# Layer 1, scalar engine: placement and gating of the next image's first four chunk loads in the last row slot

A Trainium2 kernel in raw Bass, reviewed for correctness before it was run.

## The reference

~~~python
import numpy as np
import jax
import jax.numpy as jnp
def _softmax(x, axis=-1):
    return jax.nn.softmax(x, axis=axis)
def _gelu(x):
    return jax.nn.gelu(x, approximate=True)
def _silu(x):
    return jax.nn.silu(x)
def _sigmoid(x):
    return jax.nn.sigmoid(x)
def _layernorm(x, axis=-1, eps=1e-5):
    m = jnp.mean(x, axis=axis, keepdims=True)
    v = jnp.var(x, axis=axis, keepdims=True)
    return (x - m) / jnp.sqrt(v + eps)
def _scatter_add(tgt, idx, src, axis=0):
    return tgt.at[idx].add(src)
def _segment_sum(src, seg, n):
    return jax.ops.segment_sum(src, seg, n)
kernel_name = 'mk_conv_preact_d2_conv_nchw192_122339'
def setup_inputs(seed: int = 0):
    np.random.seed(seed)
    _w = jnp.asarray
    def _rec_inputs():
        import jax
        import jax.numpy as jnp
        _gk = jax.random.key(seed)
        x = -0.001003 + 1 * jax.random.normal(jax.random.fold_in(_gk, 1), (2, 192, 64, 64), jnp.float32)
        return x
    x = _rec_inputs()
    def _L0_conv_setup():
        import jax, jax.numpy as jnp
        import numpy as np
        from jax import lax
        DIM = 192
        HEADS = 4
        EPS = 1e-12
        def _l2norm(t, axis):
            n = jnp.sqrt(jnp.sum(t * t, axis=axis, keepdims=True))
            return t / jnp.maximum(n, EPS)
        key = jax.random.key(seed)
        ks = jax.random.split(key, 8)
        b, c, h, w = (2, DIM, 64, 64)
        x = jax.random.normal(ks[0], (b, c, h, w), dtype=jnp.float32)
        w_qkv = jax.random.normal(ks[1], (3 * c, c), dtype=jnp.float32) * 0.05
        b_qkv = jax.random.normal(ks[2], (3 * c,), dtype=jnp.float32) * 0.05
        w_dw = jax.random.normal(ks[3], (3 * c, 1, 3, 3), dtype=jnp.float32) * 0.05
        b_dw = jax.random.normal(ks[4], (3 * c,), dtype=jnp.float32) * 0.05
        w_proj = jax.random.normal(ks[5], (c, c), dtype=jnp.float32) * 0.05
        b_proj = jax.random.normal(ks[6], (c,), dtype=jnp.float32) * 0.05
        temperature = jnp.ones((HEADS, 1, 1), dtype=jnp.float32)
        return {'x': x, 'w_qkv': w_qkv, 'b_qkv': b_qkv, 'w_dw': w_dw, 'b_dw': b_dw, 'w_proj': w_proj, 'b_proj': b_proj, 'temperature': temperature}
    _L0_conv_all = _L0_conv_setup()
    _L0_conv_in = {k: v for k, v in _L0_conv_all.items() if k in ('w_qkv', 'b_qkv', 'w_dw', 'b_dw', 'w_proj', 'b_proj', 'temperature', )}
    del _L0_conv_all
    def _L1_conv_setup():
        import jax, jax.numpy as jnp
        import numpy as np
        B, C, H, W = (16, 192, 48, 48)
        EPS = 1e-05
        key = jax.random.key(seed)
        ks = jax.random.split(key, 5)
        dim = C
        x = jax.random.normal(ks[0], (B, C, H, W), dtype=jnp.float32)
        ln_w = jnp.ones((dim,), dtype=jnp.float32)
        ln_b = jnp.zeros((dim,), dtype=jnp.float32)
        s = 1.0 / np.sqrt(dim)
        Wq = jax.random.uniform(ks[1], (dim, dim), jnp.float32, -s, s)
        Wk = jax.random.uniform(ks[2], (dim, dim), jnp.float32, -s, s)
        Wv = jax.random.uniform(ks[3], (dim, dim), jnp.float32, -s, s)
        w1 = jnp.ones((1,), dtype=jnp.float32)
        w2 = jnp.ones((1,), dtype=jnp.float32)
        return {'x': x, 'ln_w': ln_w, 'ln_b': ln_b, 'Wq': Wq, 'Wk': Wk, 'Wv': Wv, 'w1': w1, 'w2': w2}
    _L1_conv_all = _L1_conv_setup()
    _L1_conv_in = {k: v for k, v in _L1_conv_all.items() if k in ('ln_w', 'ln_b', 'Wq', 'Wk', 'Wv', 'w1', 'w2', )}
    del _L1_conv_all
    return {
        "x": x,
        "L0_conv_w_qkv": _L0_conv_in["w_qkv"],
        "L0_conv_b_qkv": _L0_conv_in["b_qkv"],
        "L0_conv_w_dw": _L0_conv_in["w_dw"],
        "L0_conv_b_dw": _L0_conv_in["b_dw"],
        "L0_conv_w_proj": _L0_conv_in["w_proj"],
        "L0_conv_b_proj": _L0_conv_in["b_proj"],
        "L0_conv_temperature": _L0_conv_in["temperature"],
        "L1_conv_ln_w": _L1_conv_in["ln_w"],
        "L1_conv_ln_b": _L1_conv_in["ln_b"],
        "L1_conv_Wq": _L1_conv_in["Wq"],
        "L1_conv_Wk": _L1_conv_in["Wk"],
        "L1_conv_Wv": _L1_conv_in["Wv"],
        "L1_conv_w1": _L1_conv_in["w1"],
        "L1_conv_w2": _L1_conv_in["w2"],
    }
def reference(x, L0_conv_w_qkv, L0_conv_b_qkv, L0_conv_w_dw, L0_conv_b_dw, L0_conv_w_proj, L0_conv_b_proj, L0_conv_temperature, L1_conv_ln_w, L1_conv_ln_b, L1_conv_Wq, L1_conv_Wk, L1_conv_Wv, L1_conv_w1, L1_conv_w2):
    import jax
    import jax.numpy as jnp
    def _L0_conv_ref(x, w_qkv, b_qkv, w_dw, b_dw, w_proj, b_proj, temperature):
        import jax, jax.numpy as jnp
        import numpy as np
        from jax import lax
        DIM = 192
        HEADS = 4
        EPS = 1e-12
        def _l2norm(t, axis):
            n = jnp.sqrt(jnp.sum(t * t, axis=axis, keepdims=True))
            return t / jnp.maximum(n, EPS)
        b, c, h, w = x.shape
        heads = temperature.shape[0]
        hd = c // heads
        qkv = jnp.einsum('bchw,oc->bohw', x, w_qkv) + b_qkv[None, :, None, None]
        qkv = lax.conv_general_dilated(qkv, w_dw, window_strides=(1, 1), padding=((1, 1), (1, 1)), dimension_numbers=('NCHW', 'OIHW', 'NCHW'), feature_group_count=3 * c) + b_dw[None, :, None, None]
        q, k, v = jnp.split(qkv, 3, axis=1)
        q = q.reshape(b, heads, hd, h * w)
        k = k.reshape(b, heads, hd, h * w)
        v = v.reshape(b, heads, hd, h * w)
        q = _l2norm(q, axis=2)
        k = _l2norm(k, axis=2)
        attn = jnp.einsum('bhdn,bhdm->bhnm', q, k) * temperature[None]
        attn = jax.nn.softmax(attn, axis=-1)
        out = jnp.einsum('bhnm,bhdm->bhdn', attn, v)
        out = out.reshape(b, c, h, w)
        out = jnp.einsum('bchw,oc->bohw', out, w_proj) + b_proj[None, :, None, None]
        return out
    def _L1_conv_ref(x, ln_w, ln_b, Wq, Wk, Wv, w1, w2):
        import jax, jax.numpy as jnp
        import numpy as np
        B, C, H, W = (16, 192, 48, 48)
        EPS = 1e-05
        b, c, h, w = x.shape
        xf = x.reshape(b, c, h * w).transpose(0, 2, 1)
        mu = jnp.mean(xf, axis=-1, keepdims=True)
        var = jnp.mean(jnp.square(xf - mu), axis=-1, keepdims=True)
        xn = (xf - mu) * jax.lax.rsqrt(var + EPS) * ln_w + ln_b
        Q = jnp.einsum('bnc,dc->bnd', xn, Wq)
        K = jnp.einsum('bnc,dc->bnd', xn, Wk)
        V = jnp.einsum('bnc,dc->bnd', xn, Wv)
        S = jnp.einsum('bnd,bmd->bnm', Q, K)
        attn1 = jax.nn.softmax(S, axis=-1)
        attn2 = jnp.square(jax.nn.relu(S))
        e1, e2 = (jnp.exp(w1), jnp.exp(w2))
        denom = e1 + e2
        attn = e1 / denom * attn1 + e2 / denom * attn2
        out = jnp.einsum('bnm,bmd->bnd', attn, V)
        out = out.transpose(0, 2, 1).reshape(b, c, h, w)
        return out + x
    def _gn(v, G=32, eps=1e-5):
        B_, C_, H_, W_ = v.shape
        g = v.reshape(B_, G, C_ // G, H_, W_)
        m = jnp.mean(g, axis=(2, 3, 4), keepdims=True)
        s = jnp.var(g, axis=(2, 3, 4), keepdims=True)
        return ((g - m) / jnp.sqrt(s + eps)).reshape(v.shape)
    def _ln_c(v, eps=1e-6):
        m = jnp.mean(v, axis=1, keepdims=True)
        s = jnp.var(v, axis=1, keepdims=True)
        return (v - m) / jnp.sqrt(s + eps)
    def _ln_t(v, eps=1e-5):
        m = jnp.mean(v, axis=-1, keepdims=True)
        s = jnp.var(v, axis=-1, keepdims=True)
        return (v - m) / jnp.sqrt(s + eps)
    def _to_tokens(v):
        B_, C_, H_, W_ = v.shape
        return v.reshape(B_, C_, H_ * W_).transpose(0, 2, 1)
    def _from_tokens(t, like):
        B_, C_, H_, W_ = like.shape
        return t.transpose(0, 2, 1).reshape(B_, C_, H_, W_)
    x = x + _L0_conv_ref(_gn(x), L0_conv_w_qkv, L0_conv_b_qkv, L0_conv_w_dw, L0_conv_b_dw, L0_conv_w_proj, L0_conv_b_proj, L0_conv_temperature)
    x = x + _L1_conv_ref(_gn(x), L1_conv_ln_w, L1_conv_ln_b, L1_conv_Wq, L1_conv_Wk, L1_conv_Wv, L1_conv_w1, L1_conv_w2)
    return x
_drawn_inputs = setup_inputs
def setup_inputs(seed=0):
    import zlib
    import numpy as np
    out = dict(_drawn_inputs(seed))
    spreads = {'L0_conv_temperature': (1.0, 0.6), 'L1_conv_ln_w': (1.0, 0.2), 'L1_conv_ln_b': (0.0, 0.1)}
    factors = {'L0_conv_w_qkv': 8.0}
    for name, (base, spread) in spreads.items():
        noise = np.random.default_rng([zlib.crc32(name.encode()), seed]).standard_normal(out[name].shape)
        drawn = base * np.exp(spread * noise) if base else spread * noise
        out[name] = jnp.asarray(drawn.astype(out[name].dtype))
    for name, factor in factors.items():
        out[name] = (out[name] * factor).astype(out[name].dtype)
    return out
~~~

## The kernel before

This version passed the check below.

Parts that the change does not touch are left out, as marked.

~~~python
from contextlib import ExitStack
import concourse.bass as bass
from concourse import mybir
F32 = mybir.dt.float32
F16 = mybir.dt.float16
F32R = mybir.dt.float32r
ALU = mybir.AluOpType
ACT = mybir.ActivationFunctionType
AX_X = mybir.AxisListType.X
B, C, HH, WW = 2, 192, 64, 64
N = HH * WW
HEADS, HD = 4, 48
CT, CP = 2, 96
P = 128
HALF = 64
KR = HALF + HD
CH = 512
NCH = N // CH
KT = N // P
NB = 1024
NBL = N // NB
ROWS = CH // WW
TAPS = 9
PW = WW + 2
SPLIT = 256.0
ROOT = 16.0
SAFE = 60.0
REST = P - 2 * HD
TAIL = HD - REST
MOVES = 16 * (4 + 4 + 2 + 4)
TILES_PAIR = 3
PR = 4
PAIRS = B * HEADS // 2
CONV_OPS = 2 * TAPS
SUM_M = 32
USE_FIRST = 8 + 2 + 8 + 8
USE_EVEN = 8 + 2
USE_ODD = 8 + 2 + 8 + 8
USE_PAIR = USE_EVEN + USE_ODD
GAIN = 64.0
FARTHEST = 14.0
SPAN = 8192.0
REACH = 8
# ... lines 44 to 60 left out
def layer0(nc, x, z_dram, w_qkv, vecs, temperature, consts, ss_dram, rn_dram, den_dram, o_dram, o_by_image, weights):
    with ExitStack() as ctx:
        def sb(name, shape, dt=F32, scope=None):
            return (scope or ctx).enter_context(nc.sbuf_tensor(name, shape, dt))
        def psum(name, shape):
            return ctx.enter_context(nc.psum_tensor(name, shape, F32))
        def sem(name):
            return ctx.enter_context(nc.semaphore(name))
# ... lines 69 to 74 left out
        ZS = 4
# ... lines 76 to 90 left out
        NT = B * CT
# ... lines 92 to 195 left out
        STEPS = NBL * KT
        FAR = 5
        NCONST = 3
        with nc.Block() as block:
            @block.sync
            def _(sp):
# ... lines 202 to 379 left out
                with sp.Fori(0, PAIRS - 1) as i:
                    pair(i, False)
                pair(PAIRS - 1, True)
            @block.gpsimd
            def _(pool):
# ... lines 385 to 415 left out
                with pool.Fori(0, PAIRS - 1) as i:
                    pair(i, False)
                pair(PAIRS - 1, True)
                pool.wait_ge(a_in, 16 * 9)
                pool.memset(a["spread"][:, :], 1.0).then_inc(a_set, 1)
# ... lines 421 to 425 left out
            def _(act):
                def head(slot, g, last=False):
                    act.wait_ge(cur_set, g + 1)
                    for n in range(STEPS):
# ... lines 430 to 540 left out
                with act.Fori(0, PAIRS - 1) as i:
                    head(1, 2 * i + 1)
                    head(0, 2 * i + 2)
                head(1, 2 * PAIRS - 1, True)
            @block.tensor
            def _(pe):
# ... lines 547 to 566 left out
                def sums(q, k, use):
# ... lines 568 to 570 left out
                    for c in range(4):
                        ins = pe.matmul(ps_h[c * SUM_M:(c + 1) * SUM_M, bank, :], ones_blk[0:KR, HALF - SUM_M + 1:HALF + 1],
                                        sq[:, (4 * q + c) * CH:(4 * q + c + 1) * CH], start=True, stop=True)
                    ins.then_inc(help_full, 1)
                def transpose_v(q, use):
# ... lines 576 to 583 left out
                for k, src in enumerate((mean, var)):
                    pe.wait_ge(gn_asked, k + 1)
                    pe.matmul(ps_a[0:CP, 0, 8 * k:8 * k + CT], group[:, :], src[:, :], start=True, stop=True).then_inc(gn_full, 1)
                pe.wait_ge(const_in, 16 * NCONST)
                pe.wait_ge(w_in[0], 48)
                for c in range(8):
                    project_first(0, c, uses.next())
                for k in range(2):
                    pe.wait_ge(gn1_op, 2 if k == 0 else 5)
                    pe.matmul(ps_a[0:CP, 1, 8 * k:8 * k + CT], group[:, :], total1[:, :], start=True, stop=True).then_inc(gn_full, 1)
                sums(0, 0, uses.next())
                pe.wait_ge(w_in[1], 48)
# ... lines 596 to 617 left out
                def score(slot, g, a):
# ... lines 619 to 621 left out
                    for n in (a, a + 1):
                        j, m = n // KT, n % KT
                        pe.wait_ge(exped, STEPS * g + n + 1)
                        for h in range(2):
                            cols = slice(j * NB + h * CH, j * NB + (h + 1) * CH)
                            pe.matmul(ps_s[:, n % 2, h * CH:(h + 1) * CH], k_a[:, slot, m * P:(m + 1) * P],
                                      q_a[:, slot, cols], start=True, stop=False)
                    for n in (a, a + 1):
                        j, m = n // KT, n % KT
                        for h in range(2):
                            r = REST * (2 * (n % 2) + h)
                            pe.matmul(ps_s[:, n % 2, h * CH:(h + 1) * CH], k_b[r:r + TAIL, slot, m * P:(m + 1) * P],
                                      q_b[r:r + TAIL, slot, j * CH:(j + 1) * CH], start=False, stop=True).then_inc(scores, 1)
                def head(slot, g, base, prep, pairs_moved=None, last=False):
                    uses = Uses(base)
                    def weigh(a):
# ... lines 638 to 675 left out
                def reach_weights():
# ... lines 677 to 686 left out
                    for t in range(CT):
                        ins = pe.matmul(ps_h[:, 1, HALF + t * CP:HALF + (t + 1) * CP], a["spread"][:, :], a_g[:, t, 2 * C:2 * C + CP],
                                        start=True, stop=True)
                    ins.then_inc(a_product, 1)
                def project_ahead(c):
# ... lines 692 to 726 left out
                with pe.Fori(0, PAIRS - 1) as i:
                    even(i)
                    odd(i, False)
                even(PAIRS - 1)
                odd(PAIRS - 1, True)
                for c in range(NCH):
                    project_ahead(c)
            @block.vector
            def _(dve):
# ... lines 736 to 1079 left out
                with dve.Fori(0, PAIRS - 1) as i:
                    even(i)
                    odd(i, False)
                even(PAIRS - 1)
                odd(PAIRS - 1, True)
        return {**a, "xg": a_xg}
def layer1(nc, x, o_dram, res_dram, q_dram, out, a):
    with ExitStack() as ctx:
        def sb(name, shape, dt=F32, scope=None):
            return (scope or ctx).enter_context(nc.sbuf_tensor(name, shape, dt))
        def psum(name, shape):
            return ctx.enter_context(nc.psum_tensor(name, shape, F32))
        def sem(name):
            return ctx.enter_context(nc.semaphore(name))
        QB = 1024
        NQ = N // QB
        RB = KT
        GR = 4
        NG = KT // GR
        PRO = NCH + 2 * NCH
        USE = PRO + RB * NQ
        MX, CO = NQ + 3, 4
        KC = KT // NQ
        RT = 2 * C // P
        QT = 4
        MORE = C - P
# ... lines 1106 to 1193 left out
        lo_made = [sem(f"lo_made1_{i}") for i in range(NQ)]
        turned = [sem(f"turned{i}") for i in range(NQ)]
        w_done = sem("w_done")
        ob_lo_made = sem("ob_lo_made")
# ... lines 1198 to 1201 left out
        STAT = 8
        FUSE = 2
        with nc.Block() as block:
            @block.sync
            def _(sp):
                def image(b):
# ... lines 1208 to 1221 left out
                    def store_q(c):
# ... lines 1223 to 1225 left out
                        for part in range(2):
# ... lines 1227 to 1229 left out
                            sp.dma_start(q_dram[r0 + C:r0 + 2 * P, cols],
                                         qst[CP - MORE:CP, s, part, 1, :]).then_inc(q_out[s], 16)
                    def load_q(row, s, first=False):
                        if not first:
                            sp.wait_ge(s_full, b * USE + PRO + NQ * (row - 1))
                        sp.dma_start(qs[:, s, :, :], q_dram[:, bass.ds(row * P, P)].rearrange("(t p) n -> p t n", p=P)
                                     ).then_inc(qs_in[s], 16)
                    def load_res(row, s, first=False):
                        if not first:
                            sp.wait_ge(ot_made, RB * b + row - 1)
                        sp.dma_start(res[:, s, :, :], res_dram[b, :, bass.ds(row * P, P)].rearrange("(t p) n -> p t n", p=CP)
                                     ).then_inc(res_in[s], 16)
                    def store(row, s):
                        sp.wait_ge(ot_made, RB * b + row + 1)
                        sp.dma_start(out[b, :, bass.ds(row * P, P)].rearrange("(t p) n -> p t n", p=CP),
                                     ot[:, s, :, :]).then_inc(ot_out[s], 16)
                    def turn_chunk(row, s, c, first=False):
                        cols = slice(c * QB, (c + 1) * QB)
                        if not first:
                            sp.wait_ge(w_done, NG * (RB * b + row - 2) + 2 * c + 2)
                        sp.wait_ge(hi_made[c], RB * b + row + 1)
                        sp.dma_start_transpose(at_hi[:, s, c * KC:(c + 1) * KC, :], p_hi[:, cols]).then_inc(turned[c], 16)
                        sp.wait_ge(lo_made[c], RB * b + row + 1)
                        sp.dma_start_transpose(at_lo[:, s, c * KC:(c + 1) * KC, :], p_lo[:, cols]).then_inc(turned[c], 16)
                    def slot(t, s, first=False, more_q=True):
                        for c in range(NQ):
                            if c == NQ - 1 and more_q:
# ... lines 1257 to 1262 left out
                    for c in range(NCH):
                        place_k(c)
                        if c >= 2:
                            store_q(c - 2)
                        if c == 4:
                            sp.wait_ge(q_out[0], 4 * 16 * (NCH // 2 * b + 1))
                            load_q(0, 0, True)
                            load_q(1, 1, True)
                    store_q(NCH - 2)
                    store_q(NCH - 1)
                    for s in range(2):
                        sp.wait_ge(q_out[s], 4 * 16 * NCH // 2 * (b + 1))
                    load_q(2, 0)
                    slot(0, 0, True)
                    slot(1, 1, True)
                    for t in range(2, RB):
                        slot(t, t % 2, more_q=t < RB - 3)
                    for row in (RB - 2, RB - 1):
                        store(row, row % 2)
                    for s in range(2):
                        sp.wait_ge(ot_out[s], 16 * RB // 2 * (b + 1))
                for b in range(B):
                    image(b)
            @block.gpsimd
            def _(pool):
                pool.memset(eps2[:, :], 2e-5).then_inc(eps_set, 1)
                for b in range(B):
                    pool.wait_ge(pow_asked, b + 1)
                    pool.tensor_tensor(gst[:, 3, :], gst[:, 2, :], mhalf[0:CP, 0:CT], ALU.pow).then_inc(powed, 1)
                    for c in range(NCH):
                        pool.wait_ge(xh_made, NCH * b + c + 1)
                        pool.tensor_tensor(xs[:, c % 2, 1, :, :], g[:, :, c * CH:(c + 1) * CH],
                                           xs[:, c % 2, 0, :, :], ALU.subtract).then_inc(xl_made, 1)
                    def high(row, s, c):
                        if not 0 <= row < RB:
                            return
                        cols = slice(c * QB, (c + 1) * QB)
                        pool.wait_ge(p_made[c], RB * b + row + 1)
                        if b or row:
                            pool.wait_ge(turned[c], 32 * (RB * b + row))
                        pool.tensor_copy(p_hi[:, cols], prob[s][:, cols]).then_inc(hi_made[c], 1)
                    def low(row, s, c):
                        if not 0 <= row < RB:
                            return
                        cols = slice(c * QB, (c + 1) * QB)
                        pool.wait_ge(hi_made[c], RB * b + row + 1)
                        pool.tensor_tensor(p_lo[:, cols], prob[s][:, cols], p_hi[:, cols], ALU.subtract).then_inc(lo_made[c], 1)
                    def slot(t, s):
                        high(t - 1, 1 - s, 1)
                        low(t - 1, 1 - s, 1)
                        high(t - 1, 1 - s, 2)
                        low(t - 1, 1 - s, 3)
                        low(t - 1, 1 - s, 2)
                        low(t, s, 0)
                    for t in range(RB + 1):
                        slot(t, t % 2)
            @block.scalar
            def _(act):
                act.wait_ge(eps_set, 1)
                for b in range(B):
                    def square_dev(c):
                        act.wait_ge(dev_made, NCH * b + c + 1)
                        if c >= 2:
                            act.wait_ge(var_full, NCH * b + c - 1)
                        act.activation(sq_buf[:, c % 2, :, :], g[:, :, c * CH:(c + 1) * CH], ACT.Square).then_inc(sq_made, 1)
                    def first_root(c):
                        cols = slice(c * CH, (c + 1) * CH)
                        act.wait_ge(var_full, NCH * b + c + 1)
                        act.activation(rn[0:CP, cols], ps_o[0:CP, CH:2 * CH], ACT.Abs_reciprocal_sqrt, bias=eps2[:, 0:1],
                                       scale=2.0).then_inc(root_made, 1)
                    def bias_x(c):
                        cols = slice(c * CH, (c + 1) * CH)
                        for t in range(CT):
                            act.wait_ge(ln_op, CT * (NCH * b + c) + t + 1)
                            act.activation(g[:, t, cols], g[:, t, cols], ACT.Identity, bias=pvec[:, t, 2:3]).then_inc(x_done, 1)
                    def high_x(c):
                        cols = slice(c * CH, (c + 1) * CH)
                        act.wait_ge(x_done, CT * (NCH * b + c) + CT)
                        if c >= 2:
                            act.wait_ge(k_in[c % 2], 6 * 16 * (NCH // 2 * b + c // 2))
                        act.activation(xs[:, c % 2, 0, :, :], g[:, :, cols], ACT.Copy).then_inc(xh_made, 1)
                    def high_q(c):
                        u = NCH + 2 * c
                        act.wait_ge(s_full, b * USE + u + 1)
                        if c >= 2:
                            act.wait_ge(q_out[c % 2], 4 * 16 * (NCH // 2 * b + c // 2))
                        act.activation(qst[:, c % 2, 0, :, :], ps_s[0:CP, u % 2, :].rearrange("p (t n) -> p t n", t=CT),
                                       ACT.Copy).then_inc(ph_made, 1)
                    def high_v(c):
                        u = NCH + 2 * c + 1
                        act.wait_ge(s_full, b * USE + u + 1)
                        act.activation(v_hl[:, 4 * c:4 * c + 4, 0:C], ps_s[:, u % 2, :].rearrange("p (m d) -> p m d", m=4)[:, :, 0:C],
                                       ACT.Copy).then_inc(ph_made, 1)
                    def add_normed(h, t):
                        cols = slice(h * N // 2, (h + 1) * N // 2)
                        act.wait_ge(lin_made, 2 * (b + 1))
                        act.wait_ge(g_made, 2 * CT * b + CT * h + t + 1)
                        act.activation(xg[:, t, cols], xg[:, t, cols], ACT.Identity, scale=gst[:, 2, t:t + 1],
                                       bias=gst[:, 1, t:t + 1]).then_inc(xg_made, 1)
                    act.wait_ge(stat, (STAT + NCH) * b + NCH + 2)
                    act.activation(warm[:, :], eps2[:, :], ACT.Abs_reciprocal_sqrt, bias=eps2[:, 0:1], scale=2.0)
                    add_normed(0, 0)
                    add_normed(0, 1)
                    square_dev(0)
                    for i in range(NCH + 2):
                        if i >= 2:
                            high_v(i - 2)
                        if i < NCH:
                            first_root(i)
                            if i == 0:
                                add_normed(1, 0)
                            bias_x(i)
                            if i == 0:
                                add_normed(1, 1)
                        if 1 <= i <= NCH:
                            high_q(i - 1)
                        if i + 1 < NCH:
                            square_dev(i + 1)
                        if i < NCH:
                            high_x(i)
                    def live(row):
                        return not isinstance(row, int) or 0 <= row < RB
                    def past(row, n):
                        return b or not isinstance(row, int) or row >= n
                    def relu(row, s, c):
                        if not live(row):
                            return
                        cols = slice(c * QB, (c + 1) * QB)
                        act.wait_ge(mx_op, MX * (RB * b + row) + c + 1)
                        if past(row, 2):
                            act.wait_ge(p_made[c], RB * b + row - 1)
                        act.activation(sqr[s][:, cols], neg[:, c, :], ACT.Relu, scale=-1.0).then_inc(relued[c], 1)
                    def square(row, s, c):
                        if not live(row):
                            return
                        cols = slice(c * QB, (c + 1) * QB)
                        act.wait_ge(mx_op, MX * (RB * b + row) + MX)
                        act.wait_ge(relued[c], RB * b + row + 1)
                        act.activation(sqr[s][:, cols], sqr[s][:, cols], ACT.Square, scale=inv[:, s:s + 1]).then_inc(squared[c], 1)
                    def exp_piece(row, s, c):
                        if not live(row):
                            return
                        act.wait_ge(mx_op, MX * (RB * b + row) + c + 1)
                        if past(row, 2):
                            act.wait_ge(lo_made[c], RB * b + row - 1)
                        act.activation(prob[s][:, c * QB:(c + 1) * QB], neg[:, c, :], ACT.Exp,
                                       bias=nbias[:, s, c:c + 1], scale=-1.0,
                                       accum_out=sums[:, s, c:c + 1]).then_inc(exped[c], 1)
                    def factors(row, s):
                        if not live(row):
                            return
                        act.wait_ge(mx_op, MX * (RB * b + row) + MX)
                        act.activation(fac[:, s, :], nbias[:, s, :], ACT.Exp,
                                       bias=nbmin[:, s:s + 1], scale=-1.0).then_inc(fac_made, 1)
                    def high(row, s, c):
                        if not live(row):
                            return
                        cols = slice(c * QB, (c + 1) * QB)
                        act.wait_ge(p_made[c], RB * b + row + 1)
                        if past(row, 1):
                            act.wait_ge(turned[c], 32 * (RB * b + row))
                        act.activation(p_hi[:, cols], prob[s][:, cols], ACT.Copy).then_inc(hi_made[c], 1)
                    def bring(c, of_x):
                        if b + 1 == B:
                            return
                        cols = slice(c * CH, (c + 1) * CH)
                        to, src = (xg[:, :, cols], x[b + 1]) if of_x else (o_at(b + 1, c), o_dram[b + 1])
                        act.dma_start(to, src[:, cols].rearrange("(t p) n -> p t n", p=CP)).then_inc(chunk_in[c], 16)
                    def slot(t, s, last=False):
                        exp_piece(t, s, 3)
                        factors(t, s)
                        square(t, s, 0)
                        if last:
                            act.wait_ge(s_full, b * USE + USE)
                            for c in range(NQ):
                                act.wait_ge(p_made[c], RB * (b + 1) - 1)
                            bring(0, True)
                            bring(0, False)
                        relu(t + 1, 1 - s, 0)
                        square(t, s, 3)
                        if last:
                            bring(1, True)
                            bring(1, False)
                        square(t, s, 1)
                        exp_piece(t + 1, 1 - s, 0)
                        high(t, s, 0)
                        if last:
                            bring(2, True)
                            bring(2, False)
                        square(t, s, 2)
                        relu(t + 1, 1 - s, 1)
                        high(t, s, 3)
                        exp_piece(t + 1, 1 - s, 1)
                        relu(t + 1, 1 - s, 2)
                        exp_piece(t + 1, 1 - s, 2)
                        relu(t + 1, 1 - s, 3)
                        if last:
                            bring(3, True)
                            bring(3, False)
                            for c in range(NQ):
                                act.wait_ge(relued[c], RB * (b + 1))
                                act.wait_ge(exped[c], RB * (b + 1))
                            act.wait_ge(w_done, NG * (RB * (b + 1) - 1))
                            for c in range(NQ, NCH):
                                bring(c, True)
                                bring(c, False)
                    slot(-1, 1)
                    slot(0, 0)
                    slot(1, 1)
                    with act.Fori(0, RB // 2 - 2) as r:
                        slot(2 * r + 2, 0)
                        slot(2 * r + 3, 1)
                    slot(RB - 2, 0)
                    slot(RB - 1, 1, b + 1 < B)
                    slot(RB, 0)
            @block.tensor
            def _(pe):
                pe.sem_inc(s_full, NCH)
                def project(b, c):
                    o_c = o_at(b, c)
                    pe.wait_ge(chunk_in[c], 32 * b)
                    pe.wait_ge(s_free, b * PRO + c + 1)
                    for o in range(CT):
                        for t in range(CT):
                            ins = pe.matmul(ps_s[0:CP, c % 2, o * CH:(o + 1) * CH], wp[:, t, o * CP:(o + 1) * CP],
                                            o_c[:, t, :], start=(t == 0), stop=(t == CT - 1))
                    ins.then_inc(s_full, 1)
                for b in range(B):
                    n = [NCH]
                    def pair_free():
                        n[0] += 1
                        pe.wait_ge(s_free, b * PRO + n[0])
                        return (n[0] - 1) % 2
                    for j, src in enumerate((0, 2)):
                        pe.wait_ge(stat, (STAT + NCH) * b + NCH + (2 if j == 0 else 6))
                        pe.matmul(ps_o[0:CP, j * 8:j * 8 + CT], group[:, :], gst[:, src, :], start=True, stop=True).then_inc(f_full, 1)
                    def mean_of(c):
                        pe.wait_ge(g_made, 2 * CT * b + CT * (1 + c // 4))
                        if c:
                            pe.wait_ge(dev_made, NCH * b + c)
                        for t in range(CT):
                            ins = pe.matmul(ps_o[0:CP, 0:CH], meanm[:, :], g[:, t, c * CH:(c + 1) * CH],
                                            start=(t == 0), stop=(t == CT - 1))
                        ins.then_inc(mean_full, 1)
                    def variance_of(c):
                        pe.wait_ge(sq_made, NCH * b + c + 1)
                        if c:
                            pe.wait_ge(root_op, 3 * (NCH * b + c - 1) + 1)
                        for t in range(CT):
                            ins = pe.matmul(ps_o[0:CP, CH:2 * CH], meanm[:, :], sq_buf[:, c % 2, t, :],
                                            start=(t == 0), stop=(t == CT - 1))
                        ins.then_inc(var_full, 1)
                    def q_and_v(c):
                        pe.wait_ge(x_done, CT * (NCH * b + c) + CT)
                        i = pair_free()
                        for o in range(CT):
                            for t in range(CT):
                                ins = pe.matmul(ps_s[0:CP, i, o * CH:(o + 1) * CH], wqk[:, t, o * CP:(o + 1) * CP],
                                                g[:, t, c * CH:(c + 1) * CH], start=(t == 0), stop=(t == CT - 1))
                        ins.then_inc(s_full, 1)
                        i = pair_free()
                        for m in range(4):
                            for t in range(CT):
                                ins = pe.matmul(ps_s[:, i, m * 256:m * 256 + C], g[:, t, (4 * c + m) * P:(4 * c + m + 1) * P],
                                                wv[:, t, :], start=(t == 0), stop=(t == CT - 1))
                        ins.then_inc(s_full, 1)
                    mean_of(0)
                    for i in range(NCH + 1):
                        if i < NCH:
                            variance_of(i)
                        if i + 1 < NCH:
                            mean_of(i + 1)
                        if i >= 1:
                            q_and_v(i - 1)
                    def score_half(row, s, j, u, first=False):
                        c, h = u // 2, u % 2
                        if u == 0:
                            pe.wait_ge(qs_in[s], 16 * (RB // 2 * b + j + 1))
                        if h == 0:
                            if first and c < 2:
                                pe.wait_ge(s_free, b * PRO + 2 + PRO - 1 + c)
                            else:
                                pe.wait_ge(s_taken, NQ * (RB * b + row) + c - 1)
                        cols = slice(u * CH, (u + 1) * CH)
                        terms = [(0, 0), (2, 0), (1, 1), (3, 1), (0, 2)]
                        for t, (qt, ktile) in enumerate(terms):
                            ins = pe.matmul(ps_s[:, c % 2, h * CH:(h + 1) * CH], qs[:, s, qt, :], kst[:, ktile, cols],
                                            start=(t == 0), stop=(t == len(terms) - 1))
                        if h == 1:
                            ins.then_inc(s_full, 1)
                    def weigh_group(row, s, u, first=False):
                        if u == 0 and not first:
                            pe.wait_ge(ob_made, RB * b + row - 1)
                        if u % 2 == 0:
                            pe.wait_ge(turned[u // 2], 32 * (RB * b + row + 1))
                        for m in range(GR):
                            kt = u * GR + m
                            for t, (a, wide) in enumerate(((at_hi, 2 * C), (at_lo, C))):
                                ins = pe.matmul(ps_o[:, s * CH:s * CH + wide], a[:, s, kt, :], v_hl[:, kt, 0:wide],
                                                start=(kt == 0 and t == 0), stop=(kt == KT - 1 and t == 1))
                        ins.then_inc(w_done, 1)
                    def turn_output(row, s, first=False):
                        if not first:
                            pe.wait_ge(ot_made, RB * b + row - 1)
                        pe.wait_ge(ob_made, RB * b + row + 1)
                        for t in range(CT):
                            ins = pe.transpose(ps_t[0:CP, s, t * P:(t + 1) * P], ob[:, t * CP:(t + 1) * CP], ident[:, :])
                        ins.then_inc(t_full, 1)
                    def slot(t, s, j, new=True, out=True, first=False, ahead={}):
                        for u in range(NG):
                            for c in ahead.get(u, ()):
                                if c == 0:
                                    pe.wait_ge(s_taken, NQ * RB * (b + 1))
                                project(b + 1, c)
                            if new:
                                score_half(t + 1, 1 - s, j, u)
                            if u == 2 and out:
                                turn_output(t - 2, s, first)
                            weigh_group(t - 1, 1 - s, u, first)
                    for s in range(2):
                        pe.wait_ge(k_in[s], 6 * 16 * NCH // 2 * (b + 1))
                    fresh = b == 0
                    for row in range(2):
                        for u in range(NG):
                            score_half(row, row, 0, u, row == 0)
                    slot(1, 1, 1, True, False, fresh)
                    slot(2, 0, 1, True, True, fresh)
                    slot(3, 1, 2, True, True, fresh)
                    with pe.Fori(0, RB // 2 - 3) as r:
                        slot(2 * r + 4, 0, r + 2)
                        slot(2 * r + 5, 1, r + 3)
                    slot(RB - 2, 0, RB // 2 - 1)
                    more = b + 1 < B
                    slot(RB - 1, 1, 0, False, ahead={6: (0,)} if more else {})
                    slot(RB, 0, 0, False, ahead={0: (1, 2, 3), 4: (4, 5), 6: (6, 7)} if more else {})
                    turn_output(RB - 1, 1)
            @block.vector
            def _(dve):
                dve.sem_inc(s_free, 2 + NCH)
                dve.sem_inc(stat, NCH)
                def residual(b, c):
                    cols = slice(c * CH, (c + 1) * CH)
                    dve.wait_ge(s_full, b * USE + c + 1)
                    dve.wait_ge(chunk_in[c], 32 * b)
                    for t in range(CT):
                        ins = dve.scalar_tensor_tensor(out=xg[:, t, cols], in0=ps_s[0:CP, c % 2, t * CH:(t + 1) * CH],
                                                       scalar=pvec[:, t, 0:1], in1=xg[:, t, cols],
                                                       op0=ALU.add, op1=ALU.add)
                    ins.then_inc(s_free, 1)
                    dve.wait_ge(s_free, b * PRO + 2 + c + 1)
                    for t in range(CT):
                        ins = dve.bn_stats(stats[:, t, c, :], xg[:, t, cols])
                    ins.then_inc(stat, 1)
                    dve.wait_ge(stat, (STAT + NCH) * b + c + 1)
                for b in range(B):
                    n = [NCH]
                    st = [(STAT + NCH) * b + NCH]
                    def full():
                        n[0] += 1
                        dve.wait_ge(s_full, b * USE + n[0])
                        return (n[0] - 1) % 2
                    def stat_step(ins):
                        st[0] += 1
                        ins.then_inc(stat, 1)
                        dve.wait_ge(stat, st[0])
                    for t in range(CT):
                        ins = dve.bn_aggr(mv[:, t, :], stats[:, t, :, :].rearrange("p c s -> p (c s)"))
                    stat_step(ins)
                    stat_step(dve.tensor_copy(gst[:, 0, :], mv[:, :, 0]))
                    dve.wait_ge(f_full, FUSE * b + 1)
                    stat_step(dve.tensor_tensor(gst[:, 1, :], gst[:, 0, :], ps_o[0:CP, 0:CT], ALU.subtract))
                    stat_step(dve.tensor_copy(gst[:, 0, :], ps_o[0:CP, 0:CT]))
                    stat_step(dve.tensor_tensor(gst[:, 1, :], gst[:, 1, :], gst[:, 1, :], ALU.mult))
                    stat_step(dve.tensor_tensor(gst[:, 2, :], gst[:, 1, :], mv[:, :, 1], ALU.add))
# ... lines 1637 to 1788 left out
TILE_BLOCKS = [(0, 4), (8, 9), (1, 5), (2, 6), (10, 11), (3, 7)]
def build(nc, a, out):
    consts = {k: a[k] for k in ("group", "mean", "ident", "ones_blk")}
    z_dram = nc.dram_tensor("z_scratch", [B, C, N], F32, kind="Internal").ap()
    ss_dram = nc.dram_tensor("ss_scratch", [2, N], F32, kind="Internal").ap()
    rn_dram = nc.dram_tensor("rn_scratch", [2, N], F32, kind="Internal").ap()
    den_dram = nc.dram_tensor("den_scratch", [B * HEADS, N], F32, kind="Internal").ap()
    o_dram = nc.dram_tensor("o_scratch", [B * HEADS, HD, N], F32, kind="Internal").ap()
    res_dram = nc.dram_tensor("res_scratch", [B, C, N], F32, kind="Internal").ap()
    q_dram = nc.dram_tensor("q_scratch", [4 * P, N], F16, kind="Internal").ap()
# ... lines 1799 to 1803 left out
def kernel(x, L0_conv_w_qkv, L0_conv_b_qkv, L0_conv_w_dw, L0_conv_b_dw, L0_conv_w_proj, L0_conv_b_proj,
# ... lines 1805 to 1840 left out
    }
    nc = bacc.Bacc("TRN2", target_bir_lowering=False, num_devices=1)
    arrays, aps = {}, {}
    for name, value in inputs.items():
        value = np.ascontiguousarray(value)
        arrays[f"in_{name}"] = value
        aps[name] = nc.dram_tensor(f"in_{name}", value.shape, mybir.dt.from_np(value.dtype), kind="ExternalInput").ap()
    out = nc.dram_tensor("out", [B, C, N], F32, kind="ExternalOutput").ap()
# ... lines 1849 to 1852 left out
~~~

## The change

At the end of image 0 the scalar queue prefetches the next image's `x` and layer-0 output chunks while the last attention row is being finished. The change gathers the loads of chunks 0 to 3 at the end of the slot instead of spreading them between the squares and copies. Each chunk's loads are held until the last row's high-half transpose of the same index has gone through. The bulk loads then stay behind the transposes that the tensor engine needs next.

~~~diff
--- before.py
+++ after.py
@@ -1435,31 +1435,25 @@
                         if last:
                             act.wait_ge(s_full, b * USE + USE)
                             for c in range(NQ):
                                 act.wait_ge(p_made[c], RB * (b + 1) - 1)
-                            bring(0, True)
-                            bring(0, False)
                         relu(t + 1, 1 - s, 0)
                         square(t, s, 3)
-                        if last:
-                            bring(1, True)
-                            bring(1, False)
                         square(t, s, 1)
                         exp_piece(t + 1, 1 - s, 0)
                         high(t, s, 0)
-                        if last:
-                            bring(2, True)
-                            bring(2, False)
                         square(t, s, 2)
                         relu(t + 1, 1 - s, 1)
                         high(t, s, 3)
                         exp_piece(t + 1, 1 - s, 1)
                         relu(t + 1, 1 - s, 2)
                         exp_piece(t + 1, 1 - s, 2)
                         relu(t + 1, 1 - s, 3)
                         if last:
-                            bring(3, True)
-                            bring(3, False)
+                            for c in range(NQ):
+                                act.wait_ge(turned[c], 32 * (RB * (b + 1) - 1) + 16)
+                                bring(c, True)
+                                bring(c, False)
                             for c in range(NQ):
                                 act.wait_ge(relued[c], RB * (b + 1))
                                 act.wait_ge(exped[c], RB * (b + 1))
                             act.wait_ge(w_done, NG * (RB * (b + 1) - 1))
~~~

## The check

The check is the build for the chip, then a run in the instruction-level simulator with its race detector on. The run must end, and the outputs must be finite and agree with the reference within bounds. The ways it can end:

A. it passes
B. a data race: two accesses to the same memory (SBUF, PSUM or DRAM) that nothing orders, a PSUM bank conflict among them
C. a semaphore race: a wait that different increments can meet, or an increment or clear that is not ordered with a wait and can change what the wait sees
D. deadlock or hang: instructions wait on each other for ever, whether the build finds the cycle, the simulator stops, or the run times out
E. NaN or inf turns up in an output or on the way
F. wrong values: finite, but they differ from the reference by more than the check allows
G. a read of memory that was never written or still holds another tile's data, or an access out of bounds
H. the build refuses the kernel: no space, an operand or instruction that the hardware rules do not allow, or a check of the builder such as low-precision accumulation
I. the chip stops the program with an error

## The review, before the run

The constants are N = 4096, KT = RB = 32, NQ = 4, NG = 8 and NCH = 8. `slot(RB - 1, 1, b + 1 < B)` sets `last` only for b = 0, so the new code runs once.

**Memory under the loads.** `bring` writes `xg[:, :, cols]` and `o_at(b + 1, c)`. The old guards remain earlier in the same in-order stream: `act.wait_ge(s_full, b * USE + USE)` and `act.wait_ge(p_made[c], RB * (b + 1) - 1)`. The loads only move later, so every earlier ordering still holds. Readers still go through `chunk_in[c]`, which gets 32 per chunk from two loads and is awaited at 32. With t + 1 = RB, the `relu` and `exp_piece` calls between the old and new places are dead through `live`. No new data race is visible.

**Deadlock.** PE's slot 31 runs `project(1, 0)` at u = 6, which needs `chunk_in[0]`.
- `bring(0)` now comes after `high(31, 1, 0)`, `high(31, 1, 3)` and the chunk-0 transpose. These need `p_made[0]` and `p_made[3]` of row 31.
- SP's `turn_chunk(31, …)` waits for `w_done` at 8·29 + 2c + 2. That is row 29, weighed in PE slot 30, before the blocked point.
- Chunks 1 to 3 need Pool's slot 32 and SP's in-order chunks, and neither waits on PE past u = 6.
- `turn_output(29)` is at u = 2, also before the block.
- A cycle would need DVE to evacuate row 30 or run `residual(1, 0)` before `p_made[3]` of row 31. Those lines are not shown, but the row-30 weights finish so late that this order is unlikely.
- The later wait on `w_done` at 8·31 comes after `bring(0)` to `bring(3)`, so it does not block them.

**Count on `turned[c]`.** Each row adds 16 from the `at_hi` transpose and 16 from the `at_lo` transpose. After rows 0 to 30 the value is 992, and after row 31 it is 1024. The new wait is 32·31 + 16 = 1008, so it is reachable.

**What meets that wait.** This place deserves the least trust. In `turn_chunk`, SP issues the high transpose with `.then_inc(turned[c], 16)`. It then waits only for `lo_made[c]` and issues the low transpose onto the same semaphore.
- `lo_made[c]` comes from Pool's `low`, which waits for `hi_made[c]`. That is the copy into `p_hi`, not the completion of its transpose.
- Nothing therefore orders the end of the high transpose before the start of the low one. Both can be in flight, each owing 16 increments.
- 1008 can be met by the high transpose, by the low one, or by a mix such as 9 + 7.
- Sharing SP's queue does not help. The Trainium skill's "DMA: Bandwidth & Descriptors" says completion is not FIFO per issuing engine, and that two DMAs in flight on one semaphore can satisfy an intermediate wait before the first has landed.

Every other shown wait on this semaphore is a multiple of 32 at a quiet point: `32 * (RB * b + row)` in `high` and `32 * (RB * b + row + 1)` in `weigh_group`. The next row's high transpose cannot start before the previous 32 arrive, because the `high` that feeds it waits for them. Other DMA semaphores shown follow the same form: 6·16 for `k_in`, 4·16 for `q_out`, and one per slot for `qs_in`. The new line is the first shown wait at a value inside a group.

The data would probably be right anyway, since no shown memory dependence hangs on this wait. A detector that checks which increments can satisfy a wait should still refuse it. It would pass only if completions on one DMA queue are treated as ordered.

**Other points.** Shapes, dtypes and arithmetic are unchanged. No new buffer or PSUM access appears, and `b = 1` never takes the branch.

Chances: A 0.19, B 0.03, C 0.67, D 0.08, E 0.005, F 0.01, G 0.005, H 0.005, I 0.005.

Forecast: C.

## The result

The version failed with a semaphore race.

~~~text
SemaphoreRace: Activation (I-14203) waits for semaphore $244 turned0 >= 1008, which can be met by SP (I-11850) (incremented it to 1008) and also by SP (I-11852) (incremented it to 1024): on hardware the wait may pass after either.
~~~

## The repair

A later version passed the same check. Against the failing version:

~~~diff
--- before.py
+++ after.py
@@ -1444,19 +1444,19 @@
                         square(t, s, 2)
                         relu(t + 1, 1 - s, 1)
                         high(t, s, 3)
                         exp_piece(t + 1, 1 - s, 1)
                         relu(t + 1, 1 - s, 2)
                         exp_piece(t + 1, 1 - s, 2)
                         relu(t + 1, 1 - s, 3)
                         if last:
                             for c in range(NQ):
-                                act.wait_ge(turned[c], 32 * (RB * (b + 1) - 1) + 16)
+                                act.wait_ge(turned[c], 32 * RB * (b + 1))
                                 bring(c, True)
                                 bring(c, False)
                             for c in range(NQ):
                                 act.wait_ge(relued[c], RB * (b + 1))
                                 act.wait_ge(exped[c], RB * (b + 1))
                             act.wait_ge(w_done, NG * (RB * (b + 1) - 1))
                             for c in range(NQ, NCH):
                                 bring(c, True)
                                 bring(c, False)
~~~

## Why

**The fault.** In `turn_chunk`, two transposes add to one semaphore. The first writes `at_hi` and ends in `.then_inc(turned[c], 16)`. SP then waits with `sp.wait_ge(lo_made[c], RB * b + row + 1)` and issues the transpose into `at_lo`, which also ends in `.then_inc(turned[c], 16)`.

The wait between them does not order their completions. `lo_made[c]` is raised by Pool's `low`, and `low` waits for `hi_made[c]`. That semaphore says that `p_hi` was written, not that the transpose reading `p_hi` has finished. Both transposes can therefore be in flight together, each owing 16.

**The new wait.** The change added `act.wait_ge(turned[c], 32 * (RB * (b + 1) - 1) + 16)`. The branch runs only for b = 0, so the value is 32·31 + 16 = 1008.

**The arithmetic of the message.** One row adds 32 to `turned[c]`, so rows 0 to 30 leave 992. In the simulated order, row 31's high transpose takes it to 1008 and the low one to 1024. These are the 63rd and 64th increments of 16.

The message gives those two values: I-11850 "incremented it to 1008" and I-11852 "incremented it to 1024". By that count they are the high and low transposes of row 31, chunk 0. The waiter, I-14203, is the trip of the new loop with c = 0, since the semaphore is `turned0`.

If the low transpose finished first, it would take the count from 992 to 1008 and release a wait that was meant for the high one. The wait does not say which of the two it has seen.

**The repair.** It changes one expression: the wait becomes `32 * RB * (b + 1)`, which is 1024. That is the full sum of both transposes over all 32 rows, so it can hold only when both have finished, in whatever order.

No later increment can stand in for a missing one. In image 1, the `high` that feeds row 0's transposes waits for `32 * (RB * b + row)`, which is again 1024. This cures the ambiguity and does more than quiet the checker: the value now has one meaning. The price is that each chunk's loads also wait for the low transpose of the same index.

The rest of the change has nothing to do with the fault. The repaired version keeps the `bring` calls at the end of the slot and passes. That run also shows that holding the loads back to this point, even behind the low transposes, does not deadlock.

**Other cures, not run.** The two transposes could add to separate semaphores. SP could also wait for the high transpose's 16 before issuing the low one. Dropping the new wait would remove the ambiguous test too. The version before the change had no such wait and passed, though with the loads in earlier places.

**Not settled.** The message names only `turned0`. The trips for c = 1 to 3 have the same form, but no report on them is shown. The SP lines that call `turn_chunk` are left out; the count of one call per chunk and row rests on the values in the message and on the other waits. No timing is shown.

## On a chip

The wait could also pass early on a chip: the Trainium skill's page "DMA: Bandwidth & Descriptors" says that completions on one issuing engine are not FIFO and that two DMAs in flight on one semaphore can fill each other's count. Wrong data is not shown to follow, because the version before the change passed the simulator check with these loads issued earlier and without this wait. On that evidence the likely harm is only that loads start before the high transpose they were to stay behind; no chip run is shown.

## The review in hindsight

The review named the cause and chose the right letter. The deciding step was to ask what orders the two increments: "Nothing therefore orders the end of the high transpose before the start of the low one." It reached this by following `lo_made[c]` back to Pool's `low` and seeing that it waits for the copy into `p_hi`, not for the transpose.

It had also worked out 992, 1008 and 1024, and the tool's message shows the last two. Comparing the new value with the other shown waits on `turned[c]`, all multiples of 32, showed that among them this one alone stopped inside a group. It also rejected the argument that a shared SP queue orders completions.

The deadlock section left one point open because the lines were not shown. The repaired version's pass, with a wait for even more, closes it for that version.

## What to carry to other kernels

When a change adds a wait on an existing semaphore, list every increment that feeds it and check whether the awaited value is the full sum of a group that may be in flight together. A value inside such a group does not say which DMA has finished, even when both come from one queue in program order. Wait for the group's total, as the repair here does, and check that no later group can add to the semaphore before that total is reached. To see whether two DMAs are ordered, trace the wait between them back to what raises it: a semaphore that says the source buffer was written does not say that the DMA reading it has ended.
